# Causal attention, normalisation and token-shift channel mixing with seven-product matrix multiplication

A Trainium2 kernel in raw Bass for eight cores, and a series of changes to it. Each change is traced through the code, then its result is given.

The kernel runs causal attention over 16 query blocks of 128 rows in the sequence `ORDER`, normalises the rows, and then runs a channel mix whose matrix products are each split into seven. Fp32 operands are held as bf16 high and low parts, and `triple` multiplies them with three matmuls. The tensor engine writes scores, value products and the transposes of `flip_x` to PSUM; the vector engine makes row maxima, low parts and normalised rows; the scalar engine makes exponents and high parts and copies the flips out in `rows_t`. The sync program stages loads through `STG`, transposes probabilities in `turn`, and loads weight slots into `WA` and `WB`. Every engine follows the same block sequence, and counted semaphores such as `pe_t`, `a_xt`, `v_w` and `ld_w` order them.

## The inputs

The reference program's inputs, by name, type and shape, before any split over the cores:

~~~text
L0_attn_x: float32 [8, 2048, 1024]
L0_attn_W: float32 [2048, 1024]
L0_ffn_W_r: float32 [1024, 1024]
L0_ffn_W_k: float32 [1024, 1024]
L0_ffn_W_v: float32 [1024, 1024]
L0_ffn_mu_r: float32 [1024]
L0_ffn_mu_k: float32 [1024]
~~~

## The kernel

This version passes the check below. Parts that the changes do not touch are left out, as marked.

~~~python
import contextlib
import itertools
import numpy as np
import concourse.bass as bass
import concourse.mybir as mybir
from concourse.bass_utils import run_bass_kernel_spmd
F32 = mybir.dt.float32
BF16 = mybir.dt.bfloat16
AF = mybir.ActivationFunctionType
ALU = mybir.AluOpType
AX = mybir.AxisListType
S, D = 2048, 1024
NCH = D // 128
NQ = S // 128
EPS = 1e-5
BASE = 16_416
KB = 1024
NST = 5
NROW = 6
STG_B = 513 * 4 + 12
ORDER = [15, 3, 14, 2, 13, 1, 0, 12, 11, 10, 9, 8, 7, 6, 5, 4]
LAST = ORDER[-1]
POS = {q: p for p, q in enumerate(ORDER)}
def build_program():
    nc = bass.Bass("TRN2", target_bir_lowering=False)
    def din(name, shape):
        return nc.dram_tensor(name, shape, F32, kind="ExternalInput").ap()
# ... lines 28 to 33 left out
    y_d = nc.dram_tensor("y", [S, D], F32, kind="ExternalOutput").ap()
    x1_d = nc.dram_tensor("x1", [S, D], F32, kind="Internal").ap()
    x1t_d = nc.dram_tensor("x1t", [D, S + 128], F32, kind="Internal").ap()
    wc_d = nc.dram_tensor("wc", [3, 2, 7, 512, 512], BF16, kind="Internal").ap()
    ka_d = nc.dram_tensor("ka", [D, S], F32, kind="Internal").ap()
    r_d = nc.dram_tensor("r", [S, D], F32, kind="Internal").ap()
    def at(name, shape, dt, off):
        return nc.alloc_sbuf_tensor_at(name, shape, dt, offset=BASE + off, align_bytes=4).ap()
    def hilo(name, n, w, off):
        hi = at(name + "H", [128, n * w], BF16, off).rearrange("p (c w) -> p c w", w=w)
        lo = at(name + "L", [128, n * w], BF16, off + 2 * n * w).rearrange("p (c w) -> p c w", w=w)
        return hi, lo
# ... lines 46 to 49 left out
    K = [hilo("K0", 8, 512, oA), hilo("K1", 8, 512, oB), hilo("K2", 8, 512, oC), hilo("K3", 8, 512, oE)]
    V = [hilo("V0", 4, 1024, oA + 16 * KB), hilo("V1", 4, 1024, oB + 16 * KB),
         hilo("V2", 4, 1024, oC + 16 * KB), hilo("V3", 4, 1024, oF)]
    WK, WV = hilo("WK", 8, 1024, oD), hilo("WV", 8, 1024, oE)
    XP = [hilo("XP0", 8, 512, oF), hilo("XP1", 8, 512, oG), hilo("XP2", 8, 512, oF), hilo("XP3", 8, 512, oG)]
    XQ = [hilo("XQ0", 8, 512, oE + 16 * KB), hilo("XQ1", 8, 512, oE),
          hilo("XQ2", 8, 512, oE + 16 * KB), XP[3]]
    STG = [at(f"STG{i}", [128, 513], F32, oST + i * STG_B) for i in range(NST)]
    PROB = at("PROB", [128, 2048], F32, oD)
    PROBS = at("PROBS", [128, 512], F32, oD + 28 * KB)
    PH = [at(f"PH{i}", [128, 1024], BF16, o) for i, o in enumerate([oD + 24 * KB, oD + 26 * KB, oST + 4 * STG_B])]
    PT = [at(f"PT{i}", [128, 1024], BF16, o) for i, o in enumerate([oD + 8 * KB, oD + 10 * KB, oD + 30 * KB])]
    Z = [at(f"Z{i}", [128, 1024], F32, oD + 12 * KB + i * 4 * KB) for i in range(2)]
    XTS = [at(f"XTS{i}", [128, 512], F32, oD + 20 * KB + i * 2 * KB) for i in range(2)]
    UT = at("UT", [128, 1024], F32, oX)
    def seven(name, w, off):
        return at(name, [128, 7 * w], BF16, off).rearrange("p (m w) -> p m w", w=w)
    UO = {o: (seven(f"UO{o}H", 512, o), seven(f"UO{o}L", 512, o + 7 * KB))
          for o in (oC, oC + 14 * KB, oG, oF)}
    def unit_out(u):
        return UO[oC + u % 2 * 14 * KB if u < 5 else oF if u == 7 else oG]
    def slots(name, offs):
        return [at(f"{name}{m}", [128, 4096], BF16, o).rearrange("p (h c w) -> p h c w", h=2, w=512)
                for m, o in enumerate(offs)]
    WA = slots("WA", [oE + 16 * KB, oE + 24 * KB, oG + 8 * KB, oF + 8 * KB, oF, oC, oG])
    WB = slots("WB", [oA, oA + 8 * KB, oD + 16 * KB, oA + 24 * KB, oA + 16 * KB, oB + 24 * KB, oD + 8 * KB])
    W = [WA, WB, WA]
    AC = [[(seven(f"AC{b}{p}H", 256, o), seven(f"AC{b}{p}L", 256, o + 3584)) for p, o in enumerate(offs)]
          for b, offs in enumerate([[oD + 24 * KB, oC + 8 * KB, oC + 15 * KB, oC + 22 * KB],
                                    [oE, oE + 7 * KB, oB + 8 * KB, oB + 15 * KB]])]
    TP = [at(f"TP{i}", [128, 1024], F32, o) for i, o in enumerate([oD + 4 * KB, oB, oB + 4 * KB])]
    SU = [at(f"SU{i}", [128, 1024], F32, o) for i, o in enumerate([oX, oD])]
    SN = [at(f"SN{i}", [128, 512], F32, o) for i, o in enumerate([oE + 14 * KB, oC + 29 * KB, oD + 4 * KB])]
    OUT = [at(f"OUT{i}", [128, 512], F32, o) for i, o in enumerate([oD + 6 * KB, oB + 22 * KB, oST + 4 * STG_B])]
    RR = [at(f"RR{i}", [128, 1024], F32, oA + o * KB) for i, o in enumerate([0, 4, 24, 28, 8, 12])]
    X1 = [at(f"X1_{i}", [128, 1024], F32, o)
          for i, o in enumerate([oA + 16 * KB, oA + 20 * KB, oB + 24 * KB, oB + 28 * KB, oD + 8 * KB, oD + 12 * KB])]
    IDN = at("IDN", [128, 128], F32, oM)
    MASK = at("MASK", [128, 128], F32, oM + 512)
    MUR = at("MUR", [128, NCH], F32, oM + 1024)
    MUK = at("MUK", [128, NCH], F32, oM + 1056)
    NEGM = [at(f"NEGM{i}", [128, 1], F32, oM + 1088 + 4 * i) for i in range(3)]
    MX4 = at("MX4", [128, 4], F32, oM + 1104)
    Z4 = [at(f"Z4_{i}", [128, 4], F32, oM + (1120, 1336, 1352)[i]) for i in range(3)]
    ZC = at("ZC", [128, 1], F32, oM + 1136)
    RZ = [at(f"RZ{i}", [128, 1], F32, oM + 1140 + 4 * i) for i in range(2)]
    BN = at("BN", [128, 12], F32, oM + 1152)
    MV = [at(f"MV{i}", [128, 2], F32, oM + 1200 + 8 * i) for i in range(2)]
    VE = [at(f"VE{i}", [128, 1], F32, oM + 1216 + 4 * i) for i in range(2)]
    RS = [at(f"RS{i}", [128, 1], F32, oM + 1224 + 4 * i) for i in range(2)]
    NEGH = at("NEGH", [128, 1], F32, oM + 1232)
    CONST0 = nc.alloc_sbuf_tensor_at("CONST0", [128, 1], F32, offset=BASE + oM + 1236, align_bytes=4)
    nc.const_aps.register(F32, 0.0, CONST0.ap())
    NM = [at(f"NM{i}", [128, 1], F32, oM + 1240 + 4 * i) for i in range(2)]
    NB = [at(f"NB{i}", [128, 1], F32, oM + 1248 + 4 * i) for i in range(2)]
    SM = [at(f"SM{i}", [128, 1], F32, oM + 1256 + 4 * i) for i in range(2)]
    SQ = [at(f"SQ{i}", [128, 1], F32, oM + 1264 + 4 * i) for i in range(2)]
    MUR1 = at("MUR1", [128, NCH], F32, oM + 1272)
    MUK1 = at("MUK1", [128, NCH], F32, oM + 1304)
    ZERO = at("ZERO", [128, 512], F32, oX)
    PS = [nc.alloc_psum_tensor(f"ps{i}", [128, 512], F32).ap() for i in range(8)]
    stack = contextlib.ExitStack()
    def sem(name):
        return stack.enter_context(nc.semaphore(name))
# ... lines 114 to 122 left out
    ld_r, ld_x1, st_y = ([sem(f"{n}{i}") for i in range(NROW)] for n in ("ld_r", "ld_x1", "st_y"))
    pe_p, pe_s, pe_t, pe_pv = sem("pe_p"), sem("pe_s"), sem("pe_t"), sem("pe_pv")
    pe_m = {m: sem(f"pe_m{m}") for m in range(1, 8)}
    v_step, v_st, v_p, v_pt = sem("v_step"), sem("v_st"), sem("v_p"), sem("v_pt")
# ... lines 127 to 138 left out
    def xs(tt, cc, x):
        return "st", x0_d[cc * 128:(cc + 1) * 128, tt * 512:(tt + 1) * 512], x[0][:, cc, :], x[1][:, cc, :]
    def ws(d, h, cc, w):
        c = slice(h * 512, (h + 1) * 512)
        return "st", d[cc * 128:(cc + 1) * 128, c], w[0][:, cc, c], w[1][:, cc, c]
    CH = []
    N = {}
    def add(name, items):
        N[name] = (len(CH), len(CH) + len(items))
        CH.extend(items)
    def unit(u):
        d, p = (fk_d, fr_d, fv_d)[u // 4], u % 4
        add(f"u{u}", [("w", d[c * 128:(c + 1) * 128, h * 512:(h + 1) * 512], u) for c in (p, p + 4) for h in range(2)])
    def mixed(x):
        tt, p = 3 - x % 16 // 4, x % 4
        add(f"m{x}", [("m", x1t_d[c * 128:(c + 1) * 128, tt * 512 + 127:tt * 512 + 640], 2 * x + e)
                      for e, c in enumerate((p + 4, p))])
    add("first", [y for cc in range(NCH) for y in (xs(0, cc, XP[0]), ws(wk_d, 0, cc, WK), ws(wk_d, 1, cc, WK))])
    add("wv", [ws(wv_d, h, cc, WV) for h in range(2) for cc in range(NCH)])
    add("x1", [xs(1, cc, XP[1]) for cc in range(NCH)])
# ... lines 159 to 165 left out
    add("xq0", [xs(0, cc, XQ[0]) for cc in range(NCH)])
    add("xq2", [xs(2, cc, XQ[2]) for cc in range(NCH)])
    unit(8)
    unit(9)
    add("xq1a", [xs(1, cc, XQ[1]) for cc in range(4)])
    unit(10)
    add("xq1b", [xs(1, cc, XQ[1]) for cc in range(4, 8)])
    unit(11)
    for x in range(32):
        mixed(x)
    PLACE, NTH, OLD, last = [], [], [], {}
    for n in range(len(CH)):
        i = n % NST if n < N["m0"][0] else (n - N["m0"][0]) % 4
        PLACE.append(i)
        OLD.append(last.get(i))
        NTH.append(1 if OLD[n] is None else NTH[OLD[n]] + 1)
        last[i] = n
    def landed(wait, n):
        wait(ld_st[PLACE[n]], 16 * NTH[n])
    n_plain = list(itertools.accumulate(1 if c[0] == "st" else 0 for c in CH))
    def plain(n):
        return n_plain[n]
    def half(name, a, b):
        return N[name][0] + a, N[name][0] + b
    CASTS = {11: N["xq1a"], 10: N["xq1b"]}
    UNITS = {11: 9, 10: 10, 9: 11}
    MIXES = {ORDER[11 + x]: x for x in range(4)}
    def proj(ss):
        tt, j = ss // 4, ss % 4
        return ("V" if (j >= 2) != (tt == 3) else "K"), j % 2, tt
    def G(q):
        return q // 4 + 1
    def first(q):
        return sum(G(p) for p in ORDER[:POS[q]])
    def wid(q, g):
        return min(512, (q + 1) * 128 - g * 512)
    def before(q):
        return ORDER[POS[q] - 1] if POS[q] > 0 else None
    def after(q):
        return ORDER[POS[q] + 1] if POS[q] < 15 else None
    FIRST = [(15, 0), (15, 1), (15, 2), (15, 3), (3, 0)]
    SCORES = {15: [(14, 0), (14, 1)], 3: [(14, 2), (14, 3), (2, 0)], 14: [(13, 0), (13, 1)],
              2: [(13, 2), (13, 3), (1, 0), (0, 0)], 13: [(12, 0), (12, 1)], 1: [(12, 2), (12, 3)],
              0: [(11, 0)], 12: [(11, 1), (11, 2)], LAST: []}
    for q in range(11, LAST, -1):
        SCORES[q] = [(q - 1, g) for g in range(G(q - 1))]
    def ended(blocks):
        return [c for c, g in blocks if g == G(c) - 1]
    def place(q, g):
        w = wid(q, g)
        return PS[g][:, 0:w] if q > 3 else PS[5][:, 0:w] if q == 0 else PS[4][:, 0:w]
    def prob(q, g):
        w = wid(q, g)
        return PROB[:, g * 512:g * 512 + w] if q > 3 else PROBS[:, 256:384] if q == 0 else PROBS[:, 0:w]
    def there(q, g):
        if q == 0:
            return 2
        p = before(q)
        while p is not None and (G(p) <= g or (p > 3) != (q > 3)):
            p = before(p)
        return p
    PTI, NPT, OLDPT, PHI, OLDPH, lastt, lasth = [], [], [], [], [], {}, {}
    for k in range(40):
        i = k % 3 if k < first(11) else k % 2
        j = k % 2 if k < first(7) else 2
        PTI.append(i)
        OLDPT.append(lastt.get(i))
        NPT.append(1 if OLDPT[k] is None else NPT[OLDPT[k]] + 1)
        PHI.append(j)
        OLDPH.append(lasth.get(j))
        lastt[i], lasth[j] = k, k
    def turned(wait, k):
        wait(ld_pt[PTI[k]], 16 * NPT[k])
    def t_x(q, i):
        return 2 * POS[q] + i
    def t_bank(q, i):
        return PS[5] if q == 15 else PS[4 + i]
    def stage(n):
        return n // 8
    def tokens(n):
        return (3 - n % 8 // 2) * 512
    PROD = {1: (2, 0), 2: (0, 1), 3: (6, 2), 4: (1, 6), 5: (3, 3), 6: (4, 4), 7: (5, 5)}
    ORDER_P = (1, 2, 6, 7, 5, 4, 3)
    QUARTERS = [(i, j, u) for u in range(2) for i, j in ((0, 0), (1, 1), (1, 0), (0, 1))]
    BANKS = (0, 1, 2, 3, 6, 7)
    BANKS8 = (4, 5, 2, 3, 6, 7, 0, 1)
    def bank(n, k):
        t = 7 * n + ORDER_P.index(k)
        return PS[BANKS[t % 6] if t < 14 else BANKS8[(t - 14) % 8]]
    def kept(wait, n):
        for i in range(3):
            wait(st_o[i], 16 * ((n - i + 2) // 3))
    def product_read(wait, n, k):
        if k == 1:
            wait(a_u1, n + 1)
        elif k in (6, 7, 5):
            wait(v_u[{6: 2, 7: 3, 5: 4}[k]], n + 1)
        else:
            wait(v_c[{2: 11, 4: 21, 3: 12}[k]], n + 1)
    def summed(g):
        return 8 * (g // 4) + (3, 4, 7, 8)[g % 4]
    def tp(x):
        return TP[0] if x < 4 else TP[1 + x % 2]
    def su(x):
        return SU[0] if x < 4 else SU[x % 2]
    def pair_free(wait, x):
        if x >= 6:
            wait(v_ac, 2 * (x - 1))
        elif x >= 4:
            wait(pe_s, 40)
        elif x > 0:
            wait(v_ac, 2 * x)
        else:
            wait(v_pt, first(8) + 3)
    def sync_program(sy):
        def store_unit(u):
            sy.wait_ge(v_w, u + 1)
            o, p = unit_out(u), u % 4
            for h in range(2):
                dst = wc_d[u // 4, h, :, p * 128:(p + 1) * 128, :].rearrange("m p w -> p m w")
                sy.dma_start(out=dst, in_=o[h]).then_inc(st_w, 16)
        def load(n):
            if OLD[n] is not None:
                old = CH[OLD[n]]
                if old[0] == "st":
                    sy.wait_ge(v_st, plain(OLD[n]))
                elif old[0] == "m":
                    sy.wait_ge(v_mx, old[2] + 1)
                elif old[2] < 11 and OLD[n] == N[f"u{old[2]}"][0]:
                    store_unit(old[2])
            dst = STG[PLACE[n]] if CH[n][0] == "m" else STG[PLACE[n]][:, 0:512]
            sy.dma_start(out=dst, in_=CH[n][1]).then_inc(ld_st[PLACE[n]], 16)
        def load_half(s, m, h, done):
            src = wc_d[s, h, m, :, :].rearrange("(c p) w -> p c w", p=128)
            sy.dma_start(out=W[s][m][:, h], in_=src).then_inc(done, 16)
        def load_slot(s, m, done):
            for h in range(2):
                load_half(s, m, h, done)
        def load_unit(x):
            if x < 32:
                for n in range(*N[f"m{x}"]):
                    load(n)
                return
            pair_free(sy.wait_ge, x)
            b, p = x // 4 - 8, x % 4
            t0 = (3 - b) * 512
            for e, c in enumerate((p + 4, p)):
                sy.dma_start(out=tp(x)[:, e * 512:(e + 1) * 512],
                             in_=ka_d[c * 128:(c + 1) * 128, t0:t0 + 512]).then_inc(ld_t[x % 2], 16)
# ... lines 315 to 326 left out
        def row0(g):
            n, i = 16 + g // 2, 1 - g % 2
            return tokens(n) + i * 256 + n % 2 * 128
# ... lines 330 to 353 left out
        sy.dma_start(out=MUK, in_=muk_d).then_inc(ld_c, 16)
        for n in range(12, N["xq2"][0] + 5):
            load(n)
        def turn(q, g):
            k, w = first(q) + g, wid(q, g)
            sy.wait_ge(v_pt, k + 1)
            if OLDPT[k] is not None:
                sy.wait_ge(pe_pv, OLDPT[k] + 1)
            sy.dma_start_transpose(out=PT[PTI[k]][:, 0:2 * w].rearrange("p (c s) -> p c s", s=128),
                                   in_=PH[PHI[k]][:, 0:2 * w]).then_inc(ld_pt[PTI[k]], 16)
        def loads(a, b):
            for n in range(a, b):
                load(n)
        for q in ORDER:
            for g in range(G(q)):
                if (q, g) == (13, 3):
                    loads(*half("xq2", 5, 8))
                elif (q, g) == (11, 2):
                    loads(N["u9"][0] + 1, N["xq1a"][0] + 1)
                    sy.wait_ge(pe_pv, first(12) + 4)
                    load_half(0, 4, 0, ld_w[0])
                elif (q, g) == (10, 2):
                    loads(N["u10"][0], N["xq1b"][0] + 1)
                    load_half(0, 4, 1, ld_w[0])
                elif (q, g) == (9, 2):
                    loads(*N["u11"])
                turn(q, g)
            if q == 0:
                loads(N["u8"][0], N["u9"][0] + 1)
            elif q == 11:
                loads(*half("xq1a", 1, 4))
            elif q == 10:
                loads(*half("xq1b", 1, 4))
            elif q == 9:
                load_slot(0, 3, ld_w[0])
                sy.wait_ge(pe_s, first(8) + 3)
                load_slot(0, 0, ld_w[0])
                store_unit(11)
                for i in range(2):
                    sy.wait_ge(st_xt[i], 16 * (POS[11] + 1))
                sy.wait_ge(st_zero, 32)
                load_unit(0)
                load_unit(1)
            elif q == 8:
                load_slot(0, 1, ld_w[0])
            elif q == 7:
                load_unit(2)
                load_slot(0, 5, ld_w[0])
            elif q == 6:
                load_unit(3)
                sy.wait_ge(st_w, 32 * 12)
                load_slot(0, 6, ld_wg)
            elif q == 5:
                load_slot(0, 2, ld_wg)
                for i in range(2):
                    sy.wait_ge(st_xt[i], 16 * (POS[7] + 1))
                load_unit(4)
        for x in (5, 6, 7):
            load_unit(x)
        for b in range(12):
            s = b // 4
            for u in range(2):
                y, t = 4 * b + 4 + 2 * u, 2 * (b - 8) + u
                def refill(y):
                    x = y + 4 if y + 4 < 32 else y + 2
                    if 32 <= x < 48 or y + 4 < 32:
                        if x == 8:
                            for i in range(2):
                                sy.wait_ge(st_xt[i], 16 * 16)
                        if x == 32:
                            kept(sy.wait_ge, 32)
                        load_unit(x)
                def store(k):
                    store_out(8 * b + k)
                    if k in (0, 2, 3, 5, 6) and b % 4 < 3:
                        i = 5 * (b % 4) + (0, 2, 3, 5, 6).index(k)
                        if i == 0 and b == 0:
                            sy.wait_ge(pe_pv, 40)
                            sy.wait_ge(pe_s, 40)
                        elif i == 0:
                            sy.wait_ge(pe_m[3], 8)
                        elif i == 10 and b == 2:
                            for j in range(2):
                                sy.wait_ge(st_x1[j], 16 * 8)
                        if i < 14:
                            load_half(s + 1, (0, 1, 4, 5, 3, 6, 2)[i // 2], i % 2, ld_w[s + 1])
                    if b == 7 and k == 5:
                        load_rows(0)
                        load_rows(1)
# ... lines 443 to 449 left out
                else:
# ... lines 451 to 458 left out
                    if t == 0:
                        load_rows(4)
                        load_rows(5)
                    if t > 0 and 2 * t + 4 < 16:
                        load_rows(2 * t + 4)
                        load_rows(2 * t + 5)
# ... lines 465 to 468 left out
    def gpsimd_program(gp):
        done = [0]
        def step(ins):
            ins.then_inc(g_step, 1)
            done[0] += 1
            gp.wait_ge(g_step, done[0])
        def load_z(q):
            gp.dma_start(out=Z[POS[q] % 2], in_=xtok_d[q * 128:(q + 1) * 128, :]).then_inc(ld_z[POS[q] % 2], 16)
        def rstd(m):
            if 16 <= m < 31:
# ... lines 479 to 562 left out
    def tensor_program(te):
        def triple(out, a, b, at_first, at_last):
            te.matmul(out, a[0], b[0], start=at_first, stop=False)
            te.matmul(out, a[0], b[1], start=False, stop=False)
            return te.matmul(out, a[1], b[0], start=False, stop=at_last)
        def staged(n):
            te.wait_ge(v_st, plain(n))
# ... lines 570 to 579 left out
        for ss in range(2, 16):
            kind, h, tt = proj(ss)
            for cc in range(NCH):
# ... lines 583 to 586 left out
                for j in range(4):
# ... lines 588 to 598 left out
                    if cc == NCH - 1:
                        mm.then_inc(pe_p, 1)
        def scores(blocks):
            for q, g in blocks:
                if (q, g) in ((11, 0), (7, 0), (3, 0)):
                    staged(N[{11: "xq2", 7: "xq1b", 3: "xq0"}[q]][1] - 1)
                x = XQ[q // 4]
                c = slice((q % 4) * 128, (q % 4 + 1) * 128)
                w, p = wid(q, g), there(q, g)
                if p is not None:
                    te.wait_ge(a_exp, first(p) + g + 1)
                elif q == 15 and g < 3:
                    te.wait_ge(v_p, 60)
                else:
                    te.wait_ge(v_p, 64)
                if q < 2:
                    te.wait_ge(a_xt, t_x(3, 1 - q) + 1)
                for dc in range(NCH):
                    mm = triple(place(q, g), (x[0][:, dc, c], x[1][:, dc, c]),
                                (K[g][0][:, dc, 0:w], K[g][1][:, dc, 0:w]), dc == 0, dc == NCH - 1)
                mm.then_inc(pe_s, 1)
        def flip_x(q, i):
            e = t_x(q, i)
            te.wait_ge(v_x1, POS[q] + 1)
            if e == 0:
                te.wait_ge(v_p, 64)
            elif e == 1:
                te.wait_ge(a_xt, 1)
            elif q == 3 and i == 0:
                te.wait_ge(a_exp, first(2) + 1)
            elif q == 14:
                te.wait_ge(a_exp, first(1 - i) + 1)
            else:
                te.wait_ge(a_xt, e - 1)
            for j in range(4):
                c = i * 512 + j * 128
                mm = te.transpose(t_bank(q, i)[:, j * 128:(j + 1) * 128], Z[POS[q] % 2][:, c:c + 128], IDN)
            mm.then_inc(pe_t, 1)
        def product(n, k, parts=(0, 1, 2, 3)):
            s, u, b = stage(n), n % 2, n // 2
            m, w = PROD[k]
            turn = 7 * n + ORDER_P.index(k)
            ps = bank(n, k)
            if 0 in parts:
                if k == 1 and n in (0, 8, 16):
                    te.wait_ge(ld_w[s], 32 * (5 if s == 0 else 7))
                elif k == 6 and u == 0:
                    te.wait_ge(v_ac, 8 * b + 8)
                elif k == 4 and n == 0:
                    te.wait_ge(ld_wg, 32 * 2)
                if turn < 4:
                    te.wait_ge(a_exp, 40)
                elif turn < 6:
                    te.wait_ge(v_z, 16)
                elif turn in (14, 15):
                    te.wait_ge(a_xt, 32)
                else:
                    old = turn - (6 if turn < 14 else 8)
                    product_read(te.wait_ge, old // 7, ORDER_P[old % 7])
            ac = AC[b % 2]
            for t in range(2 if s == 0 else 1):
                for p in parts:
                    if k in (1, 2) and u == 0 and t == 0:
                        te.wait_ge(v_ac, 8 * b + 2 * p + 1)
                    if s == 0:
                        c = slice((2 * u + t) * 128, (2 * u + t + 1) * 128)
                        mm = triple(ps[:, t * 256:(t + 1) * 256], (W[s][w][:, 0, p, c], W[s][w][:, 1, p, c]),
                                    (ac[p][0][:, m, :], ac[p][1][:, m, :]), t + p == 0, t + p == 4)
                    else:
                        c = slice(u * 128, (u + 1) * 128)
                        mm = triple(ps, (ac[p][0][:, m, c], ac[p][1][:, m, c]),
                                    (W[s][w][:, 0, p, :], W[s][w][:, 1, p, :]), p == 0, p == 3)
            if 3 in parts:
                mm.then_inc(pe_m[k], 1)
        te.wait_ge(ld_c, 64)
        scores(FIRST)
        for q in ORDER:
            n = G(q)
            prev = before(q)
            if q == LAST:
                product(0, 1, (0, 1, 2))
                product(0, 2, (0, 1, 2))
            elif q == 3:
                scores(SCORES[q][0:2])
                flip_x(15, 0)
                scores(SCORES[q][2:])
            elif q == 13:
                for i in range(2):
                    scores(SCORES[q][i:i + 1])
                    flip_x(14, i)
            elif q in (0, 12):
                scores(SCORES[q][0:1])
                flip_x(13 if q == 0 else 1, 0)
                flip_x(13 if q == 0 else 1, 1)
                scores(SCORES[q][1:])
            else:
                scores(SCORES[q])
            for g in range(n):
                if g == n - 1 and q < 15 and n > 1:
                    flip_x(prev, 0)
                if g == 0 and q < 15:
                    te.wait_ge(v_z, POS[q])
                turned(te.wait_ge, first(q) + g)
                pt = PT[PTI[first(q) + g]]
                w = wid(q, g)
                nj = w // 128
                for j in range(nj):
                    ph, pl = pt[:, j * 128:(j + 1) * 128], pt[:, w + j * 128:w + (j + 1) * 128]
                    vh, vl = V[g][0], V[g][1]
                    beg, end = g == 0 and j == 0, g == n - 1 and j == nj - 1
                    te.matmul(PS[6], ph, vh[:, j, 0:512], start=beg, stop=False)
                    te.matmul(PS[7], ph, vh[:, j, 512:1024], start=beg, stop=False)
                    te.matmul(PS[6], ph, vl[:, j, 0:512], start=False, stop=False)
                    te.matmul(PS[7], ph, vl[:, j, 512:1024], start=False, stop=False)
                    te.matmul(PS[6], pl, vh[:, j, 0:512], start=False, stop=end)
                    mm = te.matmul(PS[7], pl, vh[:, j, 512:1024], start=False, stop=end)
                    if j == nj - 1:
                        mm.then_inc(pe_pv, 1)
                    if g == n - 1 and j == 0 and (n > 1 or q == 3) and q < 15:
                        flip_x(prev, 1)
        for b in range(12):
            for u in range(2):
                for k in ORDER_P:
                    product(2 * b + u, k, (3,) if b == u == 0 and k in (1, 2) else (0, 1, 2, 3))
                    if b == 0 and u == 0 and k == 3:
                        flip_x(LAST, 0)
                        flip_x(LAST, 1)
    def vector_program(ve):
        done = [0]
        def step(ins):
            ins.then_inc(v_step, 1)
            done[0] += 1
            ve.wait_ge(v_step, done[0])
        def minus(out, high, full):
            return ve.scalar_tensor_tensor(out, high, -1.0, full, op0=ALU.mult, op1=ALU.add)
        def low_st(a, b):
            for n in range(a, b):
                _, _, hi, lo = CH[n]
                ve.wait_ge(a_st, plain(n))
                minus(lo, hi, STG[PLACE[n]][:, 0:512]).then_inc(v_st, 1)
        def low_p(ss):
            kind, h, tt = proj(ss)
            for j in range(4):
                ve.wait_ge(a_p, 4 * ss + j + 1)
                ps = PS[(ss % 2) * 4 + j]
                if kind == "K":
                    minus(K[tt][1][:, 4 * h + j, :], K[tt][0][:, 4 * h + j, :], ps).then_inc(v_p, 1)
# ... lines 746 to 748 left out
        def flat(t, a, b):
            return t[:, a:b, :].rearrange("p m w -> p (m w)")
        def unit_parts(u):
            n = N[f"u{u}"][0]
            return tuple(STG[PLACE[n + k]][:, 0:512] for k in range(4)) + unit_out(u)
# ... lines 754 to 770 left out
        def weight_2(u):
            b11, b12, b21, b22, oh, ol = unit_parts(u)
            ve.tensor_tensor(UT[:, 0:512], b22, b12, op=ALU.subtract)
            ve.tensor_tensor(UT[:, 512:1024], b21, UT[:, 512:1024], op=ALU.subtract).then_inc(v_ut, 1)
            ve.wait_ge(v_ut, 2 * u + 2)
            ve.wait_ge(a_w, 5 * u + 5)
            minus(flat(ol, 5, 7), flat(oh, 5, 7), UT).then_inc(v_w, 1)
        def weight_unit(u):
            weight_1(u)
            weight_2(u)
        ve.memset(NEGH, -0.5)
        ve.memset(CONST0.ap(), 0.0).then_inc(v_init, 1)
        low_st(0, 34)
        low_p(0)
        low_p(1)
# ... lines 786 to 813 left out
        def row_max(q, g):
            w = wid(q, g)
            ve.wait_ge(pe_s, first(q) + g + 1)
            if g == G(q) - 1:
                d = place(q, g)[:, w - 128:w]
                step(ve.tensor_tensor(d, d, MASK, op=ALU.add))
            step(ve.reduce_max(MX4[:, g:g + 1], place(q, g), axis=AX.X))
        def neg_max(q):
            ve.reduce_max(NEGM[POS[q] % 3], MX4[:, 0:G(q)], axis=AX.X, negate=True).then_inc(v_negm, 1)
        def low_p_t(q, g):
            k, w = first(q) + g, wid(q, g)
            ve.wait_ge(a_pt, k + 1)
            h = PH[PHI[k]]
            minus(h[:, w:2 * w], h[:, 0:w], prob(q, g)).then_inc(v_pt, 1)
        def inv_sum(q):
            ve.wait_ge(a_exp, first(q) + G(q))
            step(ve.reduce_sum(ZC, Z4[POS[q] % 3][:, 0:G(q)], axis=AX.X))
            step(ve.tensor_scalar_mul(ZC, ZC, 2.0))
            step(ve.reciprocal(RZ[POS[q] % 2], ZC))
        def variance(m, src, eps):
            for h in range(2):
                st = ve.bn_stats(BN[:, 6 * h:6 * h + 6], src[:, h * 512:(h + 1) * 512])
            step(st)
            step(ve.bn_aggr(MV[m % 2], BN))
            ve.tensor_scalar_add(VE[m % 2], MV[m % 2][:, 1:2], eps).then_inc(v_var, 1)
        def normal(m, buf):
            ve.wait_ge(g_rs, m + 1)
            return ve.tensor_scalar(buf, buf, MV[m % 2][:, 0:1], RS[m % 2],
                                    op0=ALU.subtract, op1=ALU.mult)
        def attn_rows(q):
            m = POS[q]
            ve.wait_ge(ld_z[m % 2], 16 * (m // 2 + 1))
            ve.wait_ge(pe_pv, first(q) + G(q))
            z = Z[m % 2]
            ve.scalar_tensor_tensor(z[:, 0:512], PS[6], RZ[m % 2], z[:, 0:512],
                                    op0=ALU.mult, op1=ALU.add)
            ve.scalar_tensor_tensor(z[:, 512:1024], PS[7], RZ[m % 2], z[:, 512:1024],
                                    op0=ALU.mult, op1=ALU.add).then_inc(v_z, 1)
        def attn_stats(q):
            ve.wait_ge(v_z, POS[q] + 1)
            variance(POS[q], Z[POS[q] % 2], EPS / 4)
        def mix(x):
            mu1 = MUK1 if x < 16 else MUR1
# ... lines 857 to 862 left out
        def low_unit(x):
            hi, lo = AC[x // 4 % 2][x % 4]
            ve.wait_ge(a_ac, 2 * x + 1)
            minus(flat(lo, 0, 3), flat(hi, 0, 3), tp(x)[:, 0:768]).then_inc(v_ac, 1)
            ve.wait_ge(a_ac, 2 * x + 2)
            minus(flat(lo, 3, 7), flat(hi, 3, 7), su(x)).then_inc(v_ac, 1)
        ve.wait_ge(ld_c, 64)
        for mu, mu1 in ((MUR, MUR1), (MUK, MUK1)):
            step(ve.tensor_scalar(mu1, mu, -1.0, 1.0, op0=ALU.mult, op1=ALU.add))
        def low_probs(q, a, b):
            for g in range(a, min(b, G(q))):
                low_p_t(q, g)
        for c, g in FIRST:
            row_max(c, g)
            if c in ended([(c, g)]):
                neg_max(c)
        low_probs(15, 0, 2)
        for q in ORDER:
            prev, nxt = before(q), after(q)
            early = nxt is not None and nxt not in ended(SCORES[q])
            if prev is not None:
                attn_rows(prev)
                attn_stats(prev)
            inv_sum(q)
            for i, (c, g) in enumerate(SCORES[q]):
                if i > 0 and q in UNITS:
                    (weight_1, weight_2)[i - 1](UNITS[q])
                row_max(c, g)
                if i == 0 and prev is not None:
                    normal(POS[prev], Z[POS[prev] % 2]).then_inc(v_x1, 1)
                if i == 0:
                    low_probs(q, 2, 4)
                    if early:
                        low_probs(nxt, 0, 2)
                    if q == 13:
                        low_st(*half("xq2", 0, 4))
                if c in ended([(c, g)]):
                    neg_max(c)
            if q == 13:
                low_st(*half("xq2", 4, 8))
            if q == LAST:
                normal(POS[prev], Z[POS[prev] % 2]).then_inc(v_x1, 1)
            if prev in MIXES:
                low_unit(MIXES[prev])
            if nxt is not None and not early:
                low_probs(nxt, 0, 2)
            if q in CASTS:
                low_st(*CASTS[q])
            if q == 12:
                weight_unit(8)
            if q in MIXES:
                mix(MIXES[q])
        gated = [0]
        def add_up(out, a, ps, count):
            ve.tensor_tensor(out, a, ps, op=ALU.add).then_inc(count, 1)
        def u2(n):
            ve.wait_ge(pe_m[6], n + 1)
            ve.wait_ge(a_u1, n + 1)
            if n > 0:
                ve.wait_ge(v_c[12], n)
            add_up(SN[1], SN[0], bank(n, 6), v_u[2])
        def u3(n):
            ve.wait_ge(pe_m[7], n + 1)
            ve.wait_ge(v_u[2], n + 1)
            if n > 0:
                ve.wait_ge(v_c[21], n)
            add_up(SN[2], SN[1], bank(n, 7), v_u[3])
        def u4(n):
            ve.wait_ge(v_u[3], n + 1)
            add_up(SN[1], SN[1], bank(n, 5), v_u[4])
        def quarter(b, k):
# ... lines 934 to 936 left out
            if o == 1:
                ve.wait_ge(pe_pv, 40)
            elif 3 <= o < 67:
                ve.wait_ge(st_o[o % 3], 16 * (o // 3))
# ... lines 941 to 948 left out
            if s == 2:
# ... lines 950 to 953 left out
                ve.tensor_tensor(rr, rr, OUT[o % 3], op=ALU.mult).then_inc(v_rm, 1)
        def early(g, j, sums):
            ve.wait_ge(ld_x1[g % NROW], 16 * (g // NROW + 1))
            c = slice(j * 512, (j + 1) * 512)
            rr, x1 = RR[g % NROW][:, c], X1[g % NROW][:, c]
            step(ve.tensor_tensor(OUT[1 + j], rr, sums, op=ALU.mult))
            step(ve.tensor_tensor(x1, x1, OUT[1 + j], op=ALU.add))
        def late(g, j, ps):
            c = slice(j * 512, (j + 1) * 512)
            rr, x1 = RR[g % NROW][:, c], X1[g % NROW][:, c]
            step(ve.tensor_tensor(OUT[1 + j], rr, ps, op=ALU.mult))
            return ve.tensor_tensor(x1, x1, OUT[1 + j], op=ALU.add)
# ... lines 966 to 1014 left out
    def scalar_program(sc):
        def high_st(a, b):
            for n in range(a, b):
                landed(sc.wait_ge, n)
                sc.copy(CH[n][2], STG[PLACE[n]][:, 0:512]).then_inc(a_st, 1)
# ... lines 1020 to 1028 left out
        def flat(t, a, b):
            return t[:, a:b, :].rearrange("p m w -> p (m w)")
        def weight_unit(u):
            n = N[f"u{u}"][0]
            oh = unit_out(u)[0]
            if u == 8:
                sc.wait_ge(pe_s, first(12) + 4)
            elif u > 8 or u == 6:
                sc.wait_ge(st_w, 32 * u)
            elif 2 <= u < 5:
                sc.wait_ge(st_w, 32 * (u - 1))
            for m, k in enumerate((0, 2, 3)):
                landed(sc.wait_ge, n + k)
                sc.copy(oh[:, m, :], STG[PLACE[n + k]][:, 0:512]).then_inc(a_w, 1)
            for h in range(2):
                sc.wait_ge(v_ut, 2 * u + h + 1)
                sc.copy(flat(oh, 3 + 2 * h, 5 + 2 * h), UT).then_inc(a_w, 1)
# ... lines 1046 to 1063 left out
        weight_unit(4)
        sc.wait_ge(st_w, 32 * 5)
        high_p(8)
        weight_unit(5)
        high_p(9)
        weight_unit(6)
        high_p(10)
        sc.wait_ge(st_w, 32 * 7)
        high_st(*N["x3"])
        high_p(11)
        weight_unit(7)
        sc.wait_ge(st_w, 32 * 8)
        high_p(12)
        high_p(13)
# ... lines 1078 to 1081 left out
        def expo(q, g):
            w = wid(q, g)
            if g == 0:
                sc.wait_ge(v_negm, POS[q] + 1)
            p = there(q, g)
            if p is not None:
                sc.wait_ge(v_pt, first(p) + g + 1)
            sc.activation(out=prob(q, g), in_=place(q, g), func=AF.Exp, bias=NEGM[POS[q] % 3], scale=1.0,
                          accum_out=Z4[POS[q] % 3][:, g:g + 1]).then_inc(a_exp, 1)
        def high_p_t(q, g):
            k, w = first(q) + g, wid(q, g)
            sc.wait_ge(a_exp, k + 1)
            if OLDPH[k] is not None:
                turned(sc.wait_ge, OLDPH[k])
            if k == first(7):
                sc.wait_ge(v_w, 12)
            sc.copy(PH[PHI[k]][:, 0:w], prob(q, g)).then_inc(a_pt, 1)
        def rows_t(q, i):
            sc.wait_ge(pe_t, t_x(q, i) + 1)
            if q < 15:
                sc.wait_ge(st_xt[i], 16 * POS[q])
            sc.copy(XTS[i], t_bank(q, i)).then_inc(a_xt, 1)
        def scale(x):
            mu = MUK if x < 16 else MUR
            pair_free(sc.wait_ge, x)
            for e, n in enumerate(range(*N[f"m{x}"])):
                cc = x % 4 + 4 * (1 - e)
                landed(sc.wait_ge, n)
                sc.activation(out=tp(x)[:, e * 512:(e + 1) * 512], in_=STG[PLACE[n]][:, 1:513],
                              func=AF.Identity, scale=mu[:, cc:cc + 1]).then_inc(a_mx, 1)
        def high_pieces(x):
            b, p = x // 4, x % 4
            if x == 0:
                turned(sc.wait_ge, first(7) - 1)
                turned(sc.wait_ge, first(7) - 2)
            elif x == 1:
                sc.wait_ge(pe_pv, first(8) + 3)
            elif x == 4:
                sc.wait_ge(pe_s, 40)
            elif x == 7:
                sc.wait_ge(pe_pv, 40)
            elif b >= 2 and p == 0:
                sc.wait_ge(pe_m[3], 2 * b - 2)
            if x < 32:
# ... lines 1126 to 1129 left out
        def high_sums(x):
            sc.wait_ge(g_s, x + 1)
            sc.copy(flat(AC[x // 4 % 2][x % 4][0], 3, 7), su(x)).then_inc(a_ac, 1)
        def high_unit(x):
            high_pieces(x)
            high_sums(x)
        sc.wait_ge(ld_c, 64)
        def high_probs(q, a, b):
            for g in range(a, min(b, G(q))):
                high_p_t(q, g)
        def softmax(blocks, nxt):
            chunks = ended(blocks)
            if nxt is not None and nxt not in chunks:
                high_probs(nxt, 0, 2)
            for c in chunks:
                for g in range(G(c)):
                    expo(c, g)
                    if c == nxt and g == min(1, G(c) - 1):
                        high_probs(c, 0, 2)
        softmax(FIRST, 15)
        for q in ORDER:
            prev = before(q)
            high_probs(q, 2, 4)
            if prev in MIXES:
                high_sums(MIXES[prev])
            if q in UNITS:
                weight_unit(UNITS[q])
            if q == 3:
                rows_t(15, 0)
            elif q in (13, 0, 12):
                for i in range(2):
                    rows_t({13: 14, 0: 13, 12: 1}[q], i)
            softmax(SCORES[q], after(q))
            if q == 13:
                sc.wait_ge(pe_s, first(0) + 1)
                high_st(*N["xq2"])
            if q in MIXES:
                scale(MIXES[q])
            if G(q) > 1 and q < 15:
                rows_t(prev, 0)
                rows_t(prev, 1)
            elif q == 3:
                rows_t(15, 1)
            if q == 11:
                sc.wait_ge(pe_s, first(12) + 4)
            if q in CASTS:
                high_st(*CASTS[q])
            if q == 12:
                weight_unit(8)
            if q in MIXES:
                high_pieces(MIXES[q])
        scale(4)
        scale(5)
        def copy_u1(n):
            sc.wait_ge(pe_m[1], n + 1)
            if n > 0:
                sc.wait_ge(v_u[2], n)
            sc.copy(SN[0], bank(n, 1)).then_inc(a_u1, 1)
# ... lines 1188 to 1214 left out
        def rows(m):
            x1 = X1[(m - 16) % NROW]
            sc.wait_ge(g_nb, m - 15)
            sc.activation(out=x1, in_=x1, func=AF.Identity, bias=NB[m % 2], scale=RS[m % 2]).then_inc(a_y, 1)
        for b in range(12):
            for u in range(2):
# ... lines 1221 to 1227 left out
                if b < 8:
# ... lines 1229 to 1235 left out
                    if n == 0:
                        rows_t(LAST, 0)
                        rows_t(LAST, 1)
                    finish(b, k + 2)
                    finish(b, k + 3)
# ... lines 1241 to 1259 left out
_NC_CACHE = []
# ... lines 1261 to 1263 left out
    def flip(w):
        return np.ascontiguousarray(np.asarray(w, np.float32).T)
    def cols(m):
        return np.ascontiguousarray(np.asarray(m, np.float32).reshape(NCH, 128).T)
# ... lines 1268 to 1278 left out
~~~

## The check

Each version is built for the chip and then run in the instruction-level simulator with its race detector on. The run must end, and the outputs must be finite and agree with the reference within bounds. A version can fail by a data race (a PSUM bank conflict among them), a semaphore race, a deadlock, NaN or inf, wrong values, a read of memory that it has not written, or a refusal by the build. The simulator fills memory that was never written with NaN and refuses most reads of bytes that still belong to an earlier tile.

## Change 1, to the kernel above

~~~diff
--- before.py
+++ after.py
@@ -369,25 +369,25 @@
                 if (q, g) == (13, 3):
                     loads(*half("xq2", 5, 8))
                 elif (q, g) == (11, 2):
-                    loads(N["u9"][0] + 1, N["xq1a"][0] + 1)
-                    sy.wait_ge(pe_pv, first(12) + 4)
-                    load_half(0, 4, 0, ld_w[0])
+                    loads(*half("xq1a", 1, 4))
                 elif (q, g) == (10, 2):
-                    loads(N["u10"][0], N["xq1b"][0] + 1)
-                    load_half(0, 4, 1, ld_w[0])
-                elif (q, g) == (9, 2):
-                    loads(*N["u11"])
+                    loads(*half("xq1b", 1, 4))
                 turn(q, g)
-            if q == 0:
+            if q == 13:
                 loads(N["u8"][0], N["u9"][0] + 1)
+            elif q == 12:
+                loads(N["u9"][0] + 1, N["xq1a"][0] + 1)
+                sy.wait_ge(pe_pv, first(12) + 4)
+                for m in (4, 3):
+                    load_slot(0, m, ld_w[0])
             elif q == 11:
-                loads(*half("xq1a", 1, 4))
+                loads(N["u10"][0], N["xq1b"][0] + 1)
             elif q == 10:
-                loads(*half("xq1b", 1, 4))
+                loads(*N["u11"])
             elif q == 9:
-                load_slot(0, 3, ld_w[0])
                 sy.wait_ge(pe_s, first(8) + 3)
-                load_slot(0, 0, ld_w[0])
+                for m in (0, 1):
+                    load_slot(0, m, ld_w[0])
                 store_unit(11)
                 for i in range(2):
                     sy.wait_ge(st_xt[i], 16 * (POS[11] + 1))
~~~

The change issues the loads of units 8 to 11 and several `load_slot` calls at earlier points of the sync program. Two things are to be checked: whether `ld_w[0]` at `32 * 5` means that every stage-0 slot counted on it has landed in `WA`, and whether each `v_w` and `v_st` wait can be met without a `turn` queued behind it.

Each slot adds 32 to `ld_w[0]`: 4 and 3 at q = 12, 0 and 1 at q = 9, slot 1 again at q = 8, slot 5 at q = 7. That makes 192, so 160 alone does not name slot 5. Its reader `product(0, 7)` stands behind the `v_ac` 7 wait, hence behind `scale(3)` and `landed` for `load_unit(3)`, issued after slot 5. Those loads span 128 partitions, so 16 engines, and each engine's increment lands only after its earlier writes (the Trainium skill, "DMA: Bandwidth & Descriptors"). Likewise `v_ac` 1 covers slots 4, 3, 0 and 1, and `v_ac` 5 the second, identical slot 1.

`v_st` at q = 13 needs `xq2` casts of that pass, which use transposes through block 13. `v_w` 9 after block 12 needs `weight_unit(8)`, behind copies that use transposes 18 and 19, both issued. `v_w` 10 and 11, awaited before `turn(11, 2)` and `turn(10, 2)`, need only transposes 20 and 23 of those passes. The `xq1a` and `xq1b` casts use transposes 22 and 25, issued before their waits.

Verdict: it passes the check.

Result: the version passed the check.

## Change 2, on top of change 1

~~~diff
--- before.py
+++ after.py
@@ -187,7 +187,7 @@
         return n_plain[n]
     def half(name, a, b):
         return N[name][0] + a, N[name][0] + b
-    CASTS = {11: N["xq1a"], 10: N["xq1b"]}
+    CASTS = {13: half("xq2", 4, 8), 11: N["xq1a"], 10: N["xq1b"]}
     UNITS = {11: 9, 10: 10, 9: 11}
     MIXES = {ORDER[11 + x]: x for x in range(4)}
     def proj(ss):
@@ -213,7 +213,7 @@
         return [c for c, g in blocks if g == G(c) - 1]
     def place(q, g):
         w = wid(q, g)
-        return PS[g][:, 0:w] if q > 3 else PS[5][:, 0:w] if q == 0 else PS[4][:, 0:w]
+        return PS[g][:, 0:w] if q > 3 else PS[4][:, 256:384] if q == 0 else PS[4][:, 0:w]
     def prob(q, g):
         w = wid(q, g)
         return PROB[:, g * 512:g * 512 + w] if q > 3 else PROBS[:, 256:384] if q == 0 else PROBS[:, 0:w]
@@ -239,7 +239,7 @@
     def t_x(q, i):
         return 2 * POS[q] + i
     def t_bank(q, i):
-        return PS[5] if q == 15 else PS[4 + i]
+        return PS[5] if POS[q] < 4 else PS[4 + i]
     def stage(n):
         return n // 8
     def tokens(n):
@@ -394,17 +394,15 @@
                 sy.wait_ge(st_zero, 32)
                 load_unit(0)
                 load_unit(1)
+                load_slot(0, 5, ld_w[0])
             elif q == 8:
-                load_slot(0, 1, ld_w[0])
-            elif q == 7:
-                load_unit(2)
-                load_slot(0, 5, ld_w[0])
-            elif q == 6:
-                load_unit(3)
                 sy.wait_ge(st_w, 32 * 12)
                 load_slot(0, 6, ld_wg)
+                load_unit(2)
+                load_slot(0, 2, ld_wg)
+            elif q == 7:
+                load_unit(3)
             elif q == 5:
-                load_slot(0, 2, ld_wg)
                 for i in range(2):
                     sy.wait_ge(st_xt[i], 16 * (POS[7] + 1))
                 load_unit(4)
@@ -678,19 +676,10 @@
             if q == LAST:
                 product(0, 1, (0, 1, 2))
                 product(0, 2, (0, 1, 2))
-            elif q == 3:
+            elif q in (3, 2):
                 scores(SCORES[q][0:2])
-                flip_x(15, 0)
+                flip_x(prev, 0)
                 scores(SCORES[q][2:])
-            elif q == 13:
-                for i in range(2):
-                    scores(SCORES[q][i:i + 1])
-                    flip_x(14, i)
-            elif q in (0, 12):
-                scores(SCORES[q][0:1])
-                flip_x(13 if q == 0 else 1, 0)
-                flip_x(13 if q == 0 else 1, 1)
-                scores(SCORES[q][1:])
             else:
                 scores(SCORES[q])
             for g in range(n):
@@ -714,7 +703,9 @@
                     mm = te.matmul(PS[7], pl, vh[:, j, 512:1024], start=False, stop=end)
                     if j == nj - 1:
                         mm.then_inc(pe_pv, 1)
-                    if g == n - 1 and j == 0 and (n > 1 or q == 3) and q < 15:
+                    if q in (1, 0) and j == nj - 1:
+                        flip_x(prev, 0)
+                    if g == n - 1 and j == (nj - 1 if POS[q] < 8 else 0) and q < 15:
                         flip_x(prev, 1)
         for b in range(12):
             for u in range(2):
@@ -884,22 +875,19 @@
                 attn_rows(prev)
                 attn_stats(prev)
             inv_sum(q)
+            low_probs(q, 2, 4)
+            if early:
+                low_probs(nxt, 0, 2)
+            if q == 13:
+                low_st(*half("xq2", 0, 4))
             for i, (c, g) in enumerate(SCORES[q]):
                 if i > 0 and q in UNITS:
                     (weight_1, weight_2)[i - 1](UNITS[q])
                 row_max(c, g)
                 if i == 0 and prev is not None:
                     normal(POS[prev], Z[POS[prev] % 2]).then_inc(v_x1, 1)
-                if i == 0:
-                    low_probs(q, 2, 4)
-                    if early:
-                        low_probs(nxt, 0, 2)
-                    if q == 13:
-                        low_st(*half("xq2", 0, 4))
                 if c in ended([(c, g)]):
                     neg_max(c)
-            if q == 13:
-                low_st(*half("xq2", 4, 8))
             if q == LAST:
                 normal(POS[prev], Z[POS[prev] % 2]).then_inc(v_x1, 1)
             if prev in MIXES:
@@ -1154,22 +1142,18 @@
                 high_sums(MIXES[prev])
             if q in UNITS:
                 weight_unit(UNITS[q])
-            if q == 3:
-                rows_t(15, 0)
-            elif q in (13, 0, 12):
-                for i in range(2):
-                    rows_t({13: 14, 0: 13, 12: 1}[q], i)
+            if q in (3, 2):
+                rows_t(prev, 0)
             softmax(SCORES[q], after(q))
             if q == 13:
                 sc.wait_ge(pe_s, first(0) + 1)
-                high_st(*N["xq2"])
+                high_st(*half("xq2", 0, 4))
             if q in MIXES:
                 scale(MIXES[q])
-            if G(q) > 1 and q < 15:
-                rows_t(prev, 0)
+            if prev is not None:
+                if q not in (3, 2):
+                    rows_t(prev, 0)
                 rows_t(prev, 1)
-            elif q == 3:
-                rows_t(15, 1)
             if q == 11:
                 sc.wait_ge(pe_s, first(12) + 4)
             if q in CASTS:
~~~

The change moves block 0's scores to `PS[4]` and the first four blocks' flips to `PS[5]`, and reorders flips, copies, casts and slot loads. Two things are to be checked: whether the `a_exp` count that `flip_x(14, 0)` waits for comes only from scores issued before it, and whether each flip into `PS[5]` waits until `rows_t` has copied the previous one.

`flip_x(14, 0)` waits on `te.wait_ge(a_exp, first(1 - i) + 1)`, which is 15, the exponent of (1, 0). The branch `elif q in (3, 2):` issues it after (13, 2) and (13, 3), with (1, 0) behind it in `SCORES[q][2:]`. `expo(1, 0)` needs `neg_max(1)`, whose `row_max` waits for `pe_s` 15. The tensor engine would stop there for its own later score, a deadlock at q = 2. The q = 14 pass comes earlier.

`t_bank` now puts both halves of block 3 into `PS[5]`. `flip_x(15, 1)` waits for `a_xt` 1, the copy of half 0. `flip_x(3, 0)` follows `turned` of transpose 7, whose probabilities the scalar engine copies after `rows_t(15, 1)`.

`flip_x(3, 1)` has e = 3, so `te.wait_ge(a_xt, e - 1)` asks for 2, which block 15 alone supplies. The copy of half 0 by `rows_t(3, 0)` makes `a_xt` 3. Once the products of (14, 3) are issued, the tensor engine may overwrite `PS[5]` before or during that copy: a race.

Verdict: it fails with a data race.

Result: the version failed with a data race.

~~~text
PsumBankConflict: PSUM bank conflict (core 0): Activation READ(ps5) and the earlier PE WRITE(ps5) both use PSUM bank 5, partitions 0-31, and nothing orders them: the earlier instruction is PE instruction #2048 and engine Activation is only synchronized with PE instructions through #2028. Two engines may not access one 2048-byte PSUM bank within the same 32-partition quadrant at the same time, reads included and whether or not their bytes overlap (here partitions 0-127 on PE and 0-127 on Activation): the bank is one single-ported RAM per partition and the hardware does not arbitrate. On trn2 the NEFF runs to completion and NRT reports TRAINIUM_NC_ERROR_TYPE_PSUM_COLLISION (NRT_EXEC_COMPLETED_WITH_ERR, code 1004), a colliding read can return corrupted data and a colliding Activation or DVE write is mostly dropped; measured for every pairing of a PE write, an Activation read or write and a DVE read or write in one block, clean across quadrants and across banks. Order the two with a semaphore wait, or put them on different banks. (neuron-cc's scheduler fences such pairs, in a pass concourse does not run; Tile serializes the accesses to each PSUM bank.)
[cut]
~~~

## Change 3, on top of change 1

~~~diff
--- before.py
+++ after.py
@@ -187,7 +187,7 @@
         return n_plain[n]
     def half(name, a, b):
         return N[name][0] + a, N[name][0] + b
-    CASTS = {11: N["xq1a"], 10: N["xq1b"]}
+    CASTS = {13: half("xq2", 4, 8), 11: N["xq1a"], 10: N["xq1b"]}
     UNITS = {11: 9, 10: 10, 9: 11}
     MIXES = {ORDER[11 + x]: x for x in range(4)}
     def proj(ss):
@@ -686,11 +686,6 @@
                 for i in range(2):
                     scores(SCORES[q][i:i + 1])
                     flip_x(14, i)
-            elif q in (0, 12):
-                scores(SCORES[q][0:1])
-                flip_x(13 if q == 0 else 1, 0)
-                flip_x(13 if q == 0 else 1, 1)
-                scores(SCORES[q][1:])
             else:
                 scores(SCORES[q])
             for g in range(n):
@@ -714,7 +709,9 @@
                     mm = te.matmul(PS[7], pl, vh[:, j, 512:1024], start=False, stop=end)
                     if j == nj - 1:
                         mm.then_inc(pe_pv, 1)
-                    if g == n - 1 and j == 0 and (n > 1 or q == 3) and q < 15:
+                    if q in (1, 0) and j == nj - 1:
+                        flip_x(prev, 0)
+                    if g == n - 1 and j == (nj - 1 if n == 1 else 0) and q not in (15, 2):
                         flip_x(prev, 1)
         for b in range(12):
             for u in range(2):
@@ -884,22 +881,19 @@
                 attn_rows(prev)
                 attn_stats(prev)
             inv_sum(q)
+            low_probs(q, 2, 4)
+            if early:
+                low_probs(nxt, 0, 2)
+            if q == 13:
+                low_st(*half("xq2", 0, 4))
             for i, (c, g) in enumerate(SCORES[q]):
                 if i > 0 and q in UNITS:
                     (weight_1, weight_2)[i - 1](UNITS[q])
                 row_max(c, g)
                 if i == 0 and prev is not None:
                     normal(POS[prev], Z[POS[prev] % 2]).then_inc(v_x1, 1)
-                if i == 0:
-                    low_probs(q, 2, 4)
-                    if early:
-                        low_probs(nxt, 0, 2)
-                    if q == 13:
-                        low_st(*half("xq2", 0, 4))
                 if c in ended([(c, g)]):
                     neg_max(c)
-            if q == 13:
-                low_st(*half("xq2", 4, 8))
             if q == LAST:
                 normal(POS[prev], Z[POS[prev] % 2]).then_inc(v_x1, 1)
             if prev in MIXES:
@@ -1156,20 +1150,19 @@
                 weight_unit(UNITS[q])
             if q == 3:
                 rows_t(15, 0)
-            elif q in (13, 0, 12):
-                for i in range(2):
-                    rows_t({13: 14, 0: 13, 12: 1}[q], i)
             softmax(SCORES[q], after(q))
             if q == 13:
                 sc.wait_ge(pe_s, first(0) + 1)
-                high_st(*N["xq2"])
+                high_st(*half("xq2", 0, 4))
             if q in MIXES:
                 scale(MIXES[q])
-            if G(q) > 1 and q < 15:
+            if q == 13:
+                rows_t(14, 0)
+                rows_t(14, 1)
+            if q not in (15, 3, 2):
                 rows_t(prev, 0)
+            if q not in (15, 2):
                 rows_t(prev, 1)
-            elif q == 3:
-                rows_t(15, 1)
             if q == 11:
                 sc.wait_ge(pe_s, first(12) + 4)
             if q in CASTS:
~~~

The change moves the flips and copies of blocks 13 and 1, splits the `xq2` cast, and runs `low_probs` before the row maxima. Two things are to be checked: whether `flip_x` and `rows_t` cover each half once, in `t_x` order, and whether the scalar engine can supply the `a_pt` and `a_st` awaited there without `v_x1` from the later `normal`.

The tensor engine flips block 15 at q = 3, 3 at q = 14, 14 and then 2 at q = 13. With `elif q in (0, 12):` gone, the lines after the value products flip 13 at q = 1 and 1 at q = 0; each later pass flips its predecessor, and block 4 comes last. The scalar engine copies in the same sequence: none at q = 2, `rows_t(14, 0)`, `rows_t(14, 1)` and block 2 at q = 13, then each predecessor. Both cover `t_x` 0 to 31 once, so from 6 on `te.wait_ge(a_xt, e - 1)` is the copy of that bank's previous flip.

At q = 13 the probability copies need transposes 10, 11 and 12; the last asks for `v_pt` 13, which the vector engine has just given. `high_st(*half("xq2", 0, 4))` needs `pe_s` 16, from scores of q = 2, and chunks loaded at the start. `rows_t(2, 0)`, the first copy that needs this pass's `normal` through `flip_x(2, 0)`, stands behind that cast. The second half-cast is awaited after `normal`. Elsewhere the awaited copies also precede `rows_t(prev, 0)`.

Verdict: it passes the check.

Result: the version passed the check.

## Change 4, on top of change 3

~~~diff
--- before.py
+++ after.py
@@ -394,17 +394,16 @@
                 sy.wait_ge(st_zero, 32)
                 load_unit(0)
                 load_unit(1)
+                load_slot(0, 5, ld_w[0])
             elif q == 8:
-                load_slot(0, 1, ld_w[0])
+                sy.wait_ge(st_w, 32 * 12)
+                load_slot(0, 6, ld_wg)
+                load_slot(0, 2, ld_wg)
             elif q == 7:
                 load_unit(2)
-                load_slot(0, 5, ld_w[0])
             elif q == 6:
                 load_unit(3)
-                sy.wait_ge(st_w, 32 * 12)
-                load_slot(0, 6, ld_wg)
             elif q == 5:
-                load_slot(0, 2, ld_wg)
                 for i in range(2):
                     sy.wait_ge(st_xt[i], 16 * (POS[7] + 1))
                 load_unit(4)
~~~

The change loads slot 5 at the end of block 9 and slots 6 and 2 at block 8, where the slot 1 load is dropped. Two things are to be checked: whether all score reads of `K[2]` have ended before `load_slot(0, 5, ld_w[0])` writes `WA[5]`, and whether the `ld_w[0]` and `ld_wg` totals match the waits in `product`.

`WA[5]` is 8 KB at `oC`, the bytes of the high part of `K[2]`. A score reads `K[g]` with g = 2 only where `G(q)` is at least 3, so for q of 8 or more; blocks 7 to 4 have two groups. The last such score is (8, 2), number 32 on `pe_s`. The branch for q = 9 has `sy.wait_ge(pe_s, first(8) + 3)`, with `first(8)` 29, before all its slot loads, and the increment sits on the last matmul of the score. The reads have ended before slot 5 is issued.

`ld_w[0]` now receives slots 4 and 3 at q = 12 and 0, 1 and 5 at q = 9, 32 each. That is 160, exactly `32 * 5`, so the wait in `product(0, 1)` means all five have landed. The dropped slot 1 load was a second copy. `ld_wg` receives slots 6 and 2, 64, which `product(0, 4)` awaits before it and `product(0, 3)` read them. Both overlay `oG`, the output of units 8 to 11, and both follow `sy.wait_ge(st_w, 32 * 12)`, all twelve stores, the last issued at q = 9.

Verdict: it passes the check.

Result: the version passed the check.
